# Retiming of the prologue and of the per-group attention and normalisation steps across the sync, pool, scalar and vector queues

A Trainium2 kernel in raw Bass, reviewed for correctness before it was run.

## The reference

~~~python
import numpy as np
import jax
import jax.numpy as jnp
def _softmax(x, axis=-1):
    return jax.nn.softmax(x, axis=axis)
def _gelu(x):
    return jax.nn.gelu(x, approximate=True)
def _silu(x):
    return jax.nn.silu(x)
def _sigmoid(x):
    return jax.nn.sigmoid(x)
def _layernorm(x, axis=-1, eps=1e-05):
    m = jnp.mean(x, axis=axis, keepdims=True)
    v = jnp.var(x, axis=axis, keepdims=True)
    return (x - m) / jnp.sqrt(v + eps)
def _scatter_add(tgt, idx, src, axis=0):
    return tgt.at[idx].add(src)
def _segment_sum(src, seg, n):
    return jax.ops.segment_sum(src, seg, n)
kernel_name = 'mk_recurrent_d1_jaxref_r4_18acc3'
def setup_inputs(seed: int=0):
    np.random.seed(seed)
    _w = jnp.asarray
    def _L0_attn_setup():
        import jax, jax.numpy as jnp
        import numpy as np
        B, T, V, D = (4, 512, 512, 128)
        key = jax.random.key(seed)
        ks = jax.random.split(key, 8)
        x = jax.random.normal(ks[0], (B, T, V), dtype=jnp.float32)
        Wq = 0.02 * jax.random.normal(ks[1], (V, D), dtype=jnp.float32)
        Wk = 0.02 * jax.random.normal(ks[2], (3, V, D), dtype=jnp.float32)
        Wv = 0.02 * jax.random.normal(ks[3], (3, V, D), dtype=jnp.float32)
        Wo = 0.02 * jax.random.normal(ks[4], (D, V), dtype=jnp.float32)
        Wg = 0.02 * jax.random.normal(ks[5], (V, 3), dtype=jnp.float32)
        decay_logits = jnp.array([0.0, 3.0, 5.0], dtype=jnp.float32)
        out_scale = jnp.float32(0.1)
        return {'x': x, 'Wq': Wq, 'Wk': Wk, 'Wv': Wv, 'Wo': Wo, 'Wg': Wg, 'decay_logits': decay_logits, 'out_scale': out_scale}
    _L0_attn_in = _L0_attn_setup()
    def _L0_ffn_setup():
        import jax, jax.numpy as jnp
        import numpy as np
        HIDDEN = 512
        INTER = 1376
        LUT_SIZE = 16
        def _ghost_linear(x, idx, lut):
            w = lut[idx]
            return jnp.einsum('bsh,oh->bso', x, w)
        key = jax.random.key(seed)
        k_x, k_lut, k_g, k_u, k_d = jax.random.split(key, 5)
        x = jax.random.normal(k_x, (2, 1024, HIDDEN), dtype=jnp.float32)
        lut = jax.random.normal(k_lut, (LUT_SIZE,), dtype=jnp.float32) * 0.02
        gate_idx = jax.random.randint(k_g, (INTER, HIDDEN), 0, LUT_SIZE, dtype=jnp.int32)
        up_idx = jax.random.randint(k_u, (INTER, HIDDEN), 0, LUT_SIZE, dtype=jnp.int32)
        down_idx = jax.random.randint(k_d, (HIDDEN, INTER), 0, LUT_SIZE, dtype=jnp.int32)
        return {'x': x, 'lut': lut, 'gate_idx': gate_idx, 'up_idx': up_idx, 'down_idx': down_idx}
    _L0_ffn_in = _L0_ffn_setup()
    _d = {'L0_attn_x': _L0_attn_in['x'], 'L0_attn_Wq': _L0_attn_in['Wq'], 'L0_attn_Wk': _L0_attn_in['Wk'], 'L0_attn_Wv': _L0_attn_in['Wv'], 'L0_attn_Wo': _L0_attn_in['Wo'], 'L0_attn_Wg': _L0_attn_in['Wg'], 'L0_attn_decay_logits': _L0_attn_in['decay_logits'], 'L0_attn_out_scale': _L0_attn_in['out_scale'], 'L0_ffn_lut': _L0_ffn_in['lut'], 'L0_ffn_gate_idx': _L0_ffn_in['gate_idx'], 'L0_ffn_up_idx': _L0_ffn_in['up_idx'], 'L0_ffn_down_idx': _L0_ffn_in['down_idx']}
    _x0 = _d['L0_attn_x']
    _d['L0_attn_x'] = jax.random.normal(jax.random.fold_in(jax.random.key(seed), 1), (8, 1024, 512), dtype=_x0.dtype)
    del _x0
    return _d
def reference(L0_attn_x, L0_attn_Wq, L0_attn_Wk, L0_attn_Wv, L0_attn_Wo, L0_attn_Wg, L0_attn_decay_logits, L0_attn_out_scale, L0_ffn_lut, L0_ffn_gate_idx, L0_ffn_up_idx, L0_ffn_down_idx):
    def _L0_attn_ref(x, Wq, Wk, Wv, Wo, Wg, decay_logits, out_scale):
        import jax, jax.numpy as jnp
        import numpy as np
        B, T, V, D = (4, 512, 512, 128)
        Tn = x.shape[1]
        q = x @ Wq
        gate = jax.nn.softmax(x @ Wg, axis=-1)
        pos = jnp.arange(Tn)
        diff = pos[None, :] - pos[:, None]
        causal = (diff > 0).astype(x.dtype)
        expn = jnp.maximum(diff - 1, 0).astype(x.dtype)
        blended = jnp.zeros(q.shape, dtype=x.dtype)
        for i in range(3):
            k = x @ Wk[i]
            v = x @ Wv[i]
            decay = jax.nn.sigmoid(decay_logits[i])
            w = decay ** expn * causal
            scores = jnp.einsum('btd,bsd->bts', q, k) * w[None]
            retrieved = jnp.einsum('bts,bsd->btd', scores, v)
            blended = blended + gate[..., i:i + 1] * retrieved
        return blended @ Wo * out_scale
    def _L0_ffn_ref(x, lut, gate_idx, up_idx, down_idx):
        import jax, jax.numpy as jnp
        import numpy as np
        HIDDEN = 512
        INTER = 1376
        LUT_SIZE = 16
        def _ghost_linear(x, idx, lut):
            w = lut[idx]
            return jnp.einsum('bsh,oh->bso', x, w)
        gate = _ghost_linear(x, gate_idx, lut)
        up = _ghost_linear(x, up_idx, lut)
        h = jax.nn.silu(gate) * up
        return _ghost_linear(h, down_idx, lut)
    x = L0_attn_x
    xn = _layernorm(x, axis=-1)
    s = _L0_attn_ref(xn, L0_attn_Wq, L0_attn_Wk, L0_attn_Wv, L0_attn_Wo, L0_attn_Wg, L0_attn_decay_logits, L0_attn_out_scale)
    g = _silu(_L0_ffn_ref(xn, L0_ffn_lut, L0_ffn_gate_idx, L0_ffn_up_idx, L0_ffn_down_idx))
    x = x + s * g
    return x
_drawn_inputs = setup_inputs
def setup_inputs(seed=0):
    import zlib
    import numpy as np
    out = dict(_drawn_inputs(seed))
    spreads = {}
    factors = {}
    for name, (base, spread) in spreads.items():
        noise = np.random.default_rng([zlib.crc32(name.encode()), seed]).standard_normal(out[name].shape)
        drawn = base * np.exp(spread * noise) if base else spread * noise
        out[name] = jnp.asarray(drawn.astype(out[name].dtype))
    for name, factor in factors.items():
        out[name] = (out[name] * factor).astype(out[name].dtype)
    return out
~~~

## The kernel before

This version passed the check below.

Parts that the change does not touch are left out, as marked.

~~~python
from contextlib import ExitStack
import concourse.bass as bass
from concourse import mybir
ALU = mybir.AluOpType
ACT = mybir.ActivationFunctionType
AX = mybir.AxisListType
F32 = mybir.dt.float32
F16 = mybir.dt.float16
I32 = mybir.dt.int32
RADD = bass.bass_isa.ReduceOp.add
P = 128
BANK = 512
GT = 4
GRP = GT * P
NLUT = 16
CG = 4
QR = P // CG
XP = 9
WP = 8
FP = 14
TP = 14
QP = -14
SP = -16
HP = -(5 + 2 * WP + XP)
def attention_ffn_kernel(nc, x, idx, lut, wq, wk, wv, wo, wg, decay_logits, out_scale, out):
    NTOK, V = x.shape
    D = wq.shape[1]
    NH = wk.shape[0]
    KC = V // P
    F = 1376
    FC = -(-F // P)
    FM = [min(P, F - m * P) for m in range(FC)]
    T = 1024
    NB = NTOK // T
    GPB = T // GRP
    assert GPB == 2 and KC == 4 and D == P and V == BANK and NH == 3
    NBLK = idx.shape[0]
    UNR = 3
    SLOTS = 6
    HALF = GRP // 2
    HV = V // 2
    NSET = -(-FC // 2)
    NP = 7
    NPG = NSET * NP
    MS = [[m for m in (2 * s, 2 * s + 1) if m < FC] for s in range(NSET)]
    MW = [P * len(ms) for ms in MS]
# ... lines 47 to 49 left out
    OP = [-QP, -QP, -QP - SP, XP]
    W_DOWN = 2 * KC * F
    assert NBLK * BANK >= W_DOWN + FC * V
    QKV = (1 + 2 * NH) * D + NH
    CK, CV, CGT = D, (1 + NH) * D, (1 + 2 * NH) * D
    HD = NH * D
    VB = [2, 3, 0, 1]
    TILES = [0, 2, 1, 3]
    DOWN = [3, 2, 1, 0]
    whole = W_DOWN // BANK + 1
    UNITS = [("down", b) for b in range(whole, whole + 7)]
    SETS = [5, 2, 3, 4, 1, 0]
    BASE = {}
    for s in SETS:
        if s == NSET - 1:
            BASE[s] = len(UNITS) - 1
            UNITS += [("last", 1), ("last", 0)]
        else:
            BASE[s] = len(UNITS)
            UNITS += [("quad", s, A21), ("quad", s, A22), ("quad", s, A11), ("quad", s, A12)]
    UNITS += [("down", b) for b in range(whole + 7, whole + 10)] + [("ends",)]
    NU = len(UNITS)
    EARLY = {s: n // 2 for n, s in enumerate(SETS)}
    def spans(c, col, w):
        found = []
        while w:
            n = min(w, BANK - col % BANK)
            found.append((c, col // BANK, col % BANK, n))
            c, col, w = c + n, col + n, w - n
        return found
    COLUMNS = {"ends": [(NU - 1, 0, W_DOWN, 2 * P), (NU - 1, 2 * P, (whole + 10) * BANK, 2 * P)]}
# ... lines 81 to 85 left out
    NCAST = {key: sum(len(spans(*cols[1:])) for cols in columns) for key, columns in COLUMNS.items()}
    SUM = {S1: (A21, 1, A22), S3: (A11, -1, A21), S2: (S1, -1, A11), S4: (A12, -1, S2)}
    SUMT = {T1: ("B12", "B11"), T3: ("B22", "B12"), T2: ("B22", T1), T4: ("B21", T2)}
    BANK_OF = {S1: 0, S2: 1, S3: 2, S4: 3}
    BANK_OFT = {T1: 0, T2: 1, T3: 2, T4: 3}
    PIECES = {}
    for s in SETS:
        for op, a, b in ((S4, 6, 7), (S1, 2, 3), (S3, 3, 4), (S2, 4, 5)):
            PIECES.setdefault(BASE[s] + a, []).append((s, op, 0))
            PIECES.setdefault(BASE[s] + b, []).append((s, op, 1))
    q = BASE[SETS[-2]]
    for op, a in ((T1, 4), (T3, 5), (T2, 6), (T4, 8)):
        PIECES.setdefault(q + a, []).append((None, op, 0))
        PIECES.setdefault(q + a + 1, []).append((None, op, 1))
    for p in PIECES.values():
        p.sort(key=lambda piece: -piece[2])
    ORDERED = [piece for u in range(NU) for piece in PIECES.get(u, ())]
    NTH = {piece: n for n, piece in enumerate(ORDERED)}
    BUSY = {}
    before = {}
    for n, (s, op, part) in enumerate(ORDERED):
        bank = (BANK_OFT if s is None else BANK_OF)[op]
        if part == 0:
            BUSY[s, op] = before.get(bank, 0)
        else:
            before[bank] = n + 1
    STORED, HELD = [], {}
    n = 0
    for u in UNITS:
        if u[0] == "last":
            n += 4
            for op in ((A11, A12), (A21, A22))[u[1]]:
                HELD[NSET - 1, op] = n
        else:
            n += 4 if u[0] == "ends" else 2
            if u[0] == "quad":
                HELD[u[1], u[2]] = n
        STORED.append(n)
    WRITES = {}
    for s in SETS:
        for op, u in ((A22, 1), (A11, 2), (A12, 3), (S1, 3), (S3, 4), (S2, 5), (S4, 7)):
            WRITES.setdefault(BASE[s] + u + SLOTS + 1, []).append((s, op))
    with ExitStack() as ctx:
        def sb(name, shape, dt):
            return ctx.enter_context(nc.sbuf_tensor(name, shape, dt))
        def ps(name, dt=F32):
            return ctx.enter_context(nc.psum_tensor(name, [P, BANK], dt))
        def sem(name):
            return ctx.enter_context(nc.semaphore(name))
        wd_hi = sb("wd_hi", [P, FC * V], F16)
        wd_lo = sb("wd_lo", [P, FC * V], F16)
        a_hi = sb("a_hi", [P, KC, QKV], F16)
        a_lo = sb("a_lo", [P, KC, QKV], F16)
        wo_hi = sb("wo_hi", [P, V], F16)
        wo_lo = sb("wo_lo", [P, V], F16)
        ring = sb("ring", [P, 2, NP, 2, BANK], F16)
        x_sb = sb("x_sb", [P, 2, GT, V], F32)
        xp = sb("xp", [P, 2, V], F32)
        xhat_half = sb("xhat_half", [P, GT, 2, V], F16)
        xt = sb("xt", [P, 2, 2 * KC, GRP], F16)
        xt_hi, xt_lo = xt[:, :, 0:KC], xt[:, :, KC:2 * KC]
        tt = sb("tt", [P, 4, HV], F32)
        chalf = sb("chalf", [P, 2, 2, 4 * HV], F16)
        xtc = sb("xtc", [P, 16, HALF], F16)
        q32 = sb("q32", [P, GRP], F32)
        state = sb("state", [P, HD], F32)
        faded = sb("faded", [P, HD], F32)
        mixed = sb("mixed", [P, D], F32)
# ... lines 154 to 161 left out
        fade_rows = nc.dram_tensor("fade_rows", [NH, 2 * P], F32, kind="Internal")
        codes16 = nc.dram_tensor("codes16", [NU, QR, CG * BANK], F16, kind="Internal")
        blocks = nc.dram_tensor("blocks", [NSET, NP, P, 2, BANK], F16, kind="Internal")
# ... lines 165 to 170 left out
        fade_v = sb("fade_v", [P, NH], F32)
        nhalf = sb("nhalf", [P, GT], F32)
        WO, LUT = 4, 5
        amax = sb("amax", [P, 6], F32)
        gsum = sb("gsum", [P, 5], F32)
        ebits = sb("ebits", [P, 6], I32)
        up_e = sb("up_e", [P, 6], I32)
# ... lines 178 to 188 left out
        moments = sb("moments", [P, GT, 2], F32)
        var = sb("var", [P, GT], F32)
        rstd = sb("rstd", [P, GT], F32)
        logit = sb("logit", [P, GT, NH], F32)
        lmax = sb("lmax", [P, GT], F32)
# ... lines 194 to 214 left out
        HB = FC * GRP * 2
        sizes = dict(h_hi=HB, h_lo=HB, cb=5 * BANK * 4, qk=(1 + NH) * GRP * 4, v=GT * HD * 4, vb=GT * HD * 4,
                     kn=GT * HD * 4, ph=HD * 4, bl=GRP * 4, mp=2 * HD * 4)
        build = UNR * CG * CG * BANK * 2
        region = sb("region", [P, max(sum(sizes.values()), build + KC * QKV * 4) // 4], F32)
        at = {}
# ... lines 221 to 232 left out
        XC, YC, ZC, SC = (cb[:, 0], cb[:, 1]), cb[:, 2], cb[:, 3], cb[:, 4]
# ... lines 234 to 239 left out
        vb32 = xp[:, 0, 0:HD]
        n_oh = UNR * CG * CG * BANK // 2
        onehot = region[:, 0:n_oh].bitcast(F16).rearrange("p (u j q c) -> p u j q c", u=UNR, j=CG, q=CG)
        a32 = region[:, n_oh:n_oh + KC * QKV].rearrange("p (k c) -> p k c", k=KC)
        wo32 = q32
# ... lines 245 to 248 left out
        for half in (xt[:, 1].rearrange("p k t -> p (k t)"), chalf[:, :, :, :].rearrange("p a s v -> p (a s v)")):
            codes += [half[:, n:n + CG * BANK].rearrange("p (q c) -> p q c", q=CG) for n in (0, CG * BANK)]
        assert len(codes) == SLOTS
        def landed(b):
            return 16 * (b // SLOTS + (b % SLOTS >= UNR))
        FB = [ps("F1"), ps("F2"), ps("F3"), ps("F4")]
        B = [ps("B0"), ps("B1"), ps("B2"), ps("B3")]
        LUHI = [FB[0], FB[1]]
        LULO = [FB[2], FB[3]]
        s_x = [sem("x_in0"), sem("x_in1")]
        s_y = [sem(f"y_out{t}") for t in range(GT)]
        s_first = [sem(f"first_codes{u}") for u in range(UNR)]
        s_idx = [sem(f"codes_in{u}") for u in range(SLOTS)]
        s_cast_down = sem("down_codes_cast")
        s_cast_set = {s: sem(f"set_codes_cast{s}") for s in SETS}
# ... lines 264 to 271 left out
        s_init = sem("init_step")
        s_sq = sem("squares_ready")
        s_gsum = sem("norms_ready")
        s_lscale = sem("lut_scales_ready")
        s_osc = sem("out_scale_step")
# ... lines 277 to 294 left out
        s_mv = sem("moments_done")
        s_var = sem("var_done")
        s_rstd = sem("rstd_done")
        s_xh = sem("xhat_ready")
        s_xhi = sem("xhat_hi_ready")
# ... lines 300 to 335 left out
        s_u4 = sem("u4_ready")
        s_c22 = sem("c22_ready")
        s_c12 = sem("c12_ready")
        s_c21 = sem("c21_ready")
        s_sg1 = sem("silu1_ready")
        s_sg2 = sem("silu2_ready")
        s_h1 = sem("h1_ready")
        s_h2 = sem("h2_ready")
        s_hh1 = sem("h1_hi_ready")
        s_hh2 = sem("h2_hi_ready")
        s_hl1 = sem("h1_lo_ready")
        s_hl2 = sem("h2_lo_ready")
        s_pf = sem("ffn_in_psum")
        s_pso = sem("attn_in_psum")
        s_g = sem("g_ready")
        s_y1 = sem("product_ready")
        s_yr = sem("y_ready")
        x_v = x.rearrange("(n t p) v -> n p t v", t=GT, p=P)
        out_v = out.rearrange("(n t p) v -> n p t v", t=GT, p=P)
        f_up = scale_up[:, :].bitcast(F32)
        f_down = scale_down[:, :].bitcast(F32)
        f_hf = scale_hf[:, :].bitcast(F32)
        SCORES = {2: 0, 12: 1, 24: 2, 34: 3}
        RETRIEVE = {6: 0, 17: 1, 29: 2}
        PROBS = {3: 0, 13: 1, 25: 2}
        LOWPR = {4: 0, 14: 1, 26: 2}
        MIX = {9: 0, 20: 1, 30: 2}
        MIXSUM = {10: 0, 21: 1, 31: 2}
        UPDATE = {9: 0, 18: 1, 32: 2}
        ROWS1 = {11: 0, 23: 1, 33: 2}
        ROWS2 = {12: 0, 24: 1, 34: 2}
        BLEND = {16: 0, 28: 1, 38: 2}
        EXP, GATES = 0, 4
        XHAT = {10: 0, 16: 1, 26: 2, 27: 3}
        XLOW = {11: 0, 17: 1, 27: 2, 28: 3}
        XPOSE = {15: 0, 20: 1, 31: 2, 32: 3}
        XSUM = {17: 0, 28: 1}
        XSUMHI = {18: 0, 29: 1}
        XSUMLO = {19: 0, 31: 1}
        PARTS = ((0, CK), (CK, CV), (CV, CGT), (CGT, QKV))
        NSM = 6
        NMIX = 2 * NH
        NRS = 8
        NMS = 3
        NTT = 4
        MATS = [0, 1, 2, 3, WO]
        SQUARE_AT = {6: 0, 7: 1, 8: 2, 9: 3, 10: WO}
        HIGH_AT = {18: 0, 19: 1, 21: 2, 23: 3, 25: WO}
        LOW_AT = {20: 0, 21: 1, 23: 2, 25: 3, 27: WO}
        SCALES_AT = 16
        NORM_AT = 4
        XHAT_AT = {7: 0, 9: 1, 11: 2, 13: 3}
        XLOW_AT = {8: 0, 10: 1, 12: 2, 14: 3}
        WEIGHTS_AT = {4: 0, 5: 1, 6: 2, 7: 3}
        XPOSE_AT = {16: 0, 18: 1, 20: 2, 22: 3}
        FREE = 1
        def row_group(i, g):
            return i * GPB + (GPB - 1 - g)
        def width(s):
            return 2 * MW[s]
        def held(s, op, hl):
            if s is not None:
                return (a21 if op == A21 else ring[:, s % 2, op])[:, hl, 0:width(s)]
            if op in SUMT:
                return xtc[:, 8 * hl + 2 * op:8 * hl + 2 * op + 2, :]
            k, c = 2 * (op[1] == "2"), HALF * (op[2] == "2")
            return xt[:, 0, KC * hl + k:KC * hl + k + 2, c:c + HALF]
        block = ctx.enter_context(nc.Block())
        @block.sync
        def _(sp):
            for t in range(GT):
                sp.sem_inc(s_y[t], 16 * FREE)
            for par in range(2):
                for p in range(NP):
                    sp.sem_inc(s_ring[par][p], 16 * FREE)
            sp.sem_inc(s_xtc, 32 * FREE)
            sp.dma_start(lutrow[:, :], lut.partition_broadcast(P)).then_inc(s_small, 16)
            sp.dma_start(dlog[:, :], decay_logits.partition_broadcast(P)).then_inc(s_par, 16)
            sp.dma_start(oscale[:, :], out_scale.partition_broadcast(P)).then_inc(s_par, 16)
            def load_x(par, rows):
                for t in DOWN:
# ... lines 417 to 430 left out
                sp.sem_inc(s_go, 1)
                sp.dma_start_transpose(dst, src).then_inc(done, 16)
            def transpose_x(par, j, n):
                t = TILES[j]
                sp.wait_ge(s_xlo, n)
                transpose(xt[:, par, :, t * P:(t + 1) * P], xhat_half[:, t].rearrange("p s v -> p (s v)"), s_xt[t])
            def load_codes(b):
                u = UNITS[b]
                if u[0] == "down":
                    sp.wait_ge(s_cast_down, 16 * (1 + (b >= BASE[SETS[-1]])))
                elif u[0] == "ends":
                    sp.wait_ge(s_cast_ends, 16 * NCAST["ends"])
                else:
                    s = u[1] if u[0] == "quad" else NSET - 1
                    sp.wait_ge(s_cast_set[s], 16 * NCAST[s])
                if b >= SLOTS:
                    sp.wait_ge(s_oh, CG * (b - SLOTS + 1))
                rows = codes16[b].unsqueeze(1).broadcast_to([QR, CG, CG * BANK])
                sp.dma_start(codes[b % SLOTS].rearrange("p q c -> p (q c)"), rows).then_inc(s_idx[b % SLOTS], 16)
            def write_block(s, op):
                if (s, op) in HELD:
                    sp.wait_ge(s_wst, HELD[s, op])
                else:
                    sp.wait_ge(s_sum, NTH[s, op, 1] + 1)
                w = width(s)
                sp.dma_start(blocks[s, op][:, :, 0:w], ring[:, s % 2, op, :, 0:w]).then_inc(s_wr[s % 2][op], 16)
            for b in range(UNR, NU + SLOTS + 2):
                if b < NU:
                    load_codes(b)
                if b in WEIGHTS_AT:
                    load_weights(WEIGHTS_AT[b])
                if b in XPOSE_AT:
                    transpose_x(0, XPOSE_AT[b], XPOSE_AT[b] + 1)
                for s, op in WRITES.get(b, ()):
                    write_block(s, op)
            sp.wait_ge(s_oh, CG * NU)
            def load_block(s, op):
                w = width(s)
                sp.dma_start(ring[:, s % 2, op, :, 0:w], blocks[s, op][:, :, 0:w]).then_inc(s_ring[s % 2][op], 16)
            def group(i, g, last):
                gi = i * GPB + g
                if not last:
                    nxt = row_group(i + (g + 1) // GPB, (g + 1) % GPB)
                    for t in DOWN:
                        sp.wait_ge(s_y[t], 16 * (gi + FREE))
                        sp.sem_inc(s_go, 1)
                        sp.dma_start(x_sb[:, 1 - g, t], x_v[nxt][:, t]).then_inc(s_x[1 - g], 16)
                sp.wait_ge(s_qkl, gi * (1 + NH) + 1 + NH)
                for s, half in enumerate((qk_hi, qk_lo)):
                    transpose(k_nat[:, s], half[:, 1:].rearrange("p j t -> p (j t)"), s_kn)
                def blend(n):
                    t = DOWN[n]
                    sp.wait_ge(s_rs, (gi * GT + n + 2) * NRS)
                    transpose(blend_t[:, t], mixed_half[:, n % 2].rearrange("p s d -> p (s d)"), s_bl[t])
                for n in range(NPG):
                    s, op = n // NP, n % NP
                    if s + 2 < NSET or not last:
                        sp.wait_ge(s_pp, gi * NPG + n + 1)
                        load_block((s + 2) % NSET, op)
                    if n in XPOSE and not last:
                        transpose_x(1 - g, XPOSE[n], gi * GT + GT + XPOSE[n] + 1)
                    if n in BLEND:
                        blend(BLEND[n])
                if not last:
                    for pair in range(2):
                        sp.wait_ge(s_tl, gi * 2 + pair + 1)
                        transpose(xtc[:, :, pair * P:(pair + 1) * P], chalf[:, pair].rearrange("p s v -> p (s v)"),
                                  s_xtc)
                for d, t in enumerate(DOWN):
                    if d == 1:
                        blend(GT - 1)
                    sp.wait_ge(s_yr, gi * GT + d + 1 + FREE)
                    sp.sem_inc(s_go, 1)
                    sp.dma_start(out_v[row_group(i, g)][:, t], x_sb[:, g, t]).then_inc(s_y[t], 16)
            for par in range(2):
                for p in range(NP):
                    sp.wait_ge(s_wr[par][p], 16 * NSET // 2)
            with sp.Fori(0, NB - 1) as i:
                for g in range(GPB):
                    group(i, g, False)
            for g in range(GPB):
                group(NB - 1, g, g == GPB - 1)
            for t in range(GT):
                sp.wait_ge(s_y[t], 16 * (NB * GPB + FREE))
        @block.gpsimd
        def _(pool):
            G_ = nc.gpsimd
            pool.sem_inc(s_hl1, 2 * FREE)
            pool.sem_inc(s_hl2, 2 * FREE)
            pool.sem_inc(s_tt, 2 * NTT * FREE)
            pool.sem_inc(s_ms, NMS * FREE)
            for b in range(UNR):
                rows = idx[UNITS[b][1]].rearrange("p q c -> p (q c)").unsqueeze(1).broadcast_to([QR, CG, CG * BANK])
                pool.dma_start(codes[b].rearrange("p q c -> p (q c)"), rows).then_inc(s_first[b], 16)
            def cast(u, c, col, w, done):
                for c, b, at0, n in spans(c, col, w):
                    pool.dma_start(codes16[u].rearrange("r (q c) -> (r q) c", q=CG)[:, c:c + n],
                                   idx[b].rearrange("r q c -> (r q) c")[:, at0:at0 + n]).then_inc(done, 16)
            def cast_down(b0, b1):
                u0, n = UNITS.index(("down", b0)), b1 - b0
                pool.dma_start(codes16[u0:u0 + n].rearrange("b p c -> (b p) c"),
                               idx[b0:b1].rearrange("b p q c -> (b p) (q c)")).then_inc(s_cast_down, 16)
            cast_down(whole + 3, whole + 7)
            G_.iota(pidx[:, :], pattern=[[0, 1]], base=0, channel_multiplier=1).then_inc(s_const, 1)
            G_.memset(eye4, 0.0).then_inc(s_cstep, 1)
            G_.memset(flip[:, :], 0.0).then_inc(s_cstep, 1)
            G_.memset(nhalf[:, :], -0.5).then_inc(s_cstep, 1)
            G_.memset(fade_end, 0.0).then_inc(s_cstep, 1)
            G_.memset(plus[:, :], 0.0).then_inc(s_cstep, 1)
            G_.memset(minus[:, :], 0.0).then_inc(s_cstep, 1)
            pool.wait_ge(s_cstep, 6)
            G_.affine_select(out=eye4, in_=eye4, compare_op=ALU.not_equal, fill=1.0, base=0,
                             pattern=[[-1, CG], [-CG, QR]], channel_multiplier=1).then_inc(s_const, 1)
            G_.affine_select(out=flip[:, :], in_=flip[:, :], compare_op=ALU.not_equal, fill=1.0,
                             base=-(P - 1), pattern=[[1, P]], channel_multiplier=1).then_inc(s_const, 1)
            for m, one in ((plus, 1.0), (minus, -1.0)):
                G_.affine_select(out=m[:, :], in_=m[:, :], compare_op=ALU.not_equal, fill=one, base=0,
                                 pattern=[[-1, P]], channel_multiplier=1).then_inc(s_eye, 1)
            def cast_set(s):
                for u, c, col, w in COLUMNS[s]:
                    cast(u, c, col, w, s_cast_set[s])
            cast_set(SETS[0])
            cast_set(SETS[1])
            pool.wait_ge(s_var, 2)
            G_.tensor_tensor(rstd[:, :], var[:, :], nhalf[:, :], ALU.pow).then_inc(s_rstd, 1)
            cast_set(SETS[2])
            cast_set(SETS[3])
            pool.wait_ge(s_sq, 5)
            G_.partition_all_reduce(gsum[:, :], amax[:, 0:5], P, RADD).then_inc(s_gsum, 1)
            cast_set(SETS[4])
            cast_set(SETS[5])
            cast_down(whole + 7, whole + 10)
            for u, c, col, w in COLUMNS["ends"]:
                cast(u, c, col, w, s_cast_ends)
            G_.iota(fade_s[:, :], pattern=[[0, NH]], base=0, channel_multiplier=1,
                    allow_small_or_imprecise_dtypes=True).then_inc(s_cstep, 1)
            G_.iota(fade_t[:, :], pattern=[[0, NH]], base=P - 1, channel_multiplier=-1,
                    allow_small_or_imprecise_dtypes=True).then_inc(s_cstep, 1)
            G_.memset(fade_tile[:, :], float(P)).then_inc(s_cstep, 1)
            pool.wait_ge(s_dec, 3)
            pool.wait_ge(s_cstep, 9)
            for m in (fade_t, fade_s, fade_tile):
                G_.tensor_tensor(m[:, :], decay[:, :], m[:, :], ALU.pow).then_inc(s_pow, 1)
            with nc.allow_non_contiguous_dma(reason="384 values, once"):
                pool.dma_start(fade_rows[:, P:2 * P], fade_end).then_inc(s_row, 16)
                pool.wait_ge(s_pow, 1)
                pool.dma_start(fade_rows[:, 0:P].rearrange("h t -> t h"), fade_t[:, :]).then_inc(s_row, 16)
                pool.wait_ge(s_row, 32)
                pool.dma_start(mask_up[:, :, :], bass.AP(fade_rows, 1, [[1, P], [2 * P, NH], [1, P]])).then_inc(s_mrow, 16)
            def heads(ap):
                return ap.rearrange("p (h c) -> p h c", h=NH)
            def group(i, g, last):
                gi = i * GPB + g
                if not last:
                    pool.wait_ge(s_var, 2 * gi + 4)
                    G_.tensor_tensor(rstd[:, :], var[:, :], nhalf[:, :], ALU.pow).then_inc(s_rstd, 1)
                def low1(s):
                    c, M, w = gi * NSET + s + 1, FM[MS[s][0]], len(MS[s])
                    ms = slice(2 * s, 2 * s + w)
                    pool.wait_ge(s_hh1, c)
                    G_.tensor_tensor(h_lo[0:M, ms, 0:HALF], XC[s % 2][0:M, 0:w], h_hi[0:M, ms, 0:HALF],
# ... lines 592 to 636 left out
                for n in range(NPG):
# ... lines 638 to 642 left out
                    if n in LOWPR:
                        low_probs(LOWPR[n])
                    if n in MIXSUM:
                        mix_sum(MIXSUM[n])
                    if n in XLOW and not last:
                        x_low(XLOW[n])
                    if n in XSUM and not last:
                        x_sums(XSUM[n])
                    if n in XSUMLO and not last:
                        x_sums_low(XSUMLO[n])
                low1(NSET - 1)
                low2(NSET - 1)
# ... lines 655 to 662 left out
        def _(act):
# ... lines 664 to 672 left out
            def square(n):
                if n == 0:
                    act.wait_ge(s_w, 16 * (2 + 2 * NH))
                if n == WO:
                    act.wait_ge(s_wo, 16)
                    src, dst = wo32[:, :], wo_hi[:, :]
                else:
                    src, dst = a32[:, :, slice(*PARTS[n])], a_hi[:, :, slice(*PARTS[n])]
                nc.scalar.activation(dst, src, ACT.Square, accum_out=amax[:, n:n + 1]).then_inc(s_sq, 1)
            def high(n):
                if n == 0:
                    act.wait_ge(s_scale, 2)
                if n == WO:
                    src, dst = wo32[:, :], wo_hi[:, :]
                else:
# ... lines 688 to 713 left out
            def store_sum(s, op, part):
# ... lines 715 to 717 left out
                else:
                    if part == 0 and EARLY[s]:
                        act.wait_ge(s_wr[s % 2][op], 16 * EARLY[s])
                    copy(held(s, op, part), B[BANK_OF[op]][:, 0:width(s)]).then_inc(s_sum, 1)
            for b in range(NU):
                store(b)
                if b in XHAT_AT:
                    x_high(XHAT_AT[b], XHAT_AT[b] + 1)
                for piece in PIECES.get(b, ()):
                    store_sum(*piece)
                if b in SQUARE_AT:
                    square(SQUARE_AT[b])
                if b in HIGH_AT:
                    high(HIGH_AT[b])
            act.wait_ge(s_pmask, 1)
            copy(mask[:, :, :].rearrange("p h t -> p (h t)"), B[3][:, 0:HD], scale=2.0 ** SP).then_inc(s_mask, 1)
            def group(i, g, last):
# ... lines 735 to 788 left out
                for n in range(NPG):
# ... lines 790 to 803 left out
                    if n in PROBS:
                        high_probs(PROBS[n])
                    if n in MIX:
                        mix(MIX[n])
                    if n in XHAT and not last:
                        x_high(XHAT[n], gi * GT + GT + XHAT[n] + 1)
                    if n in XSUMHI and not last:
                        act.wait_ge(s_tt, (gi * 2 + 3 + XSUMHI[n]) * NTT)
                        copy(chalf[:, XSUMHI[n], 0], tt[:, :, :].rearrange("p c v -> p (c v)")).then_inc(s_th, 1)
                high1(NSET - 1)
                high2(NSET - 1)
# ... lines 815 to 829 left out
        def _(dve):
            V_ = nc.vector
# ... lines 832 to 839 left out
            def norm(par, loads, gi):
                def aggregate(t):
                    V_.bn_aggr(moments[:, t], stats[:, t]).then_inc(s_mv, 1)
                def variance(a, b):
                    V_.tensor_scalar(var[:, a:b], moments[:, a:b, 1], 1e-5, 2.0 ** (-2 * XP), ALU.add,
                                     ALU.mult).then_inc(s_var, 1)
                n0 = gi * GT
                dve.wait_ge(s_x[par], loads)
# ... lines 848 to 860 left out
            def xhat_tile(par, gi, j):
                t = TILES[j]
                if j == 0:
                    dve.wait_ge(s_rstd, gi + 1)
                V_.tensor_scalar(xp[:, j % 2], x_sb[:, par, t], moments[:, t, 0:1], rstd[:, t:t + 1],
                                 ALU.subtract, ALU.mult).then_inc(s_xh, 1)
            def x_low(j, n):
# ... lines 868 to 870 left out
            def compare(b):
                u = b % UNR
                if b < UNR:
                    dve.wait_ge(s_first[u], 16)
                else:
                    dve.wait_ge(s_idx[b % SLOTS], landed(b))
                    dve.wait_ge(s_lu, b - UNR + 1)
                for j in range(CG):
                    V_.tensor_scalar(onehot[:, u, j], codes[b % SLOTS], code[:, j:j + 1], None,
                                     ALU.is_equal).then_inc(s_oh, 1)
            def low_part(n, order):
                dve.wait_ge(s_ahi, order + 1)
                if n == WO:
                    src, dst, hi = wo32[:, :], wo_lo[:, :], wo_hi[:, :]
                else:
# ... lines 886 to 914 left out
            step(V_.tensor_reduce(lutcol[:, :], lutpick[:, :, :], AX.X, ALU.add))
            step(V_.tensor_reduce(amax[:, LUT:LUT + 1], lutrow[:, :], AX.X, ALU.max, apply_absolute_value=True))
            exponents(amax[:, LUT:LUT + 1], slice(LUT, LUT + 1), 90.0, 165.0)
            shifted(scale_up[:, LUT:LUT + 1], up_e[:, LUT:LUT + 1], s_lscale)
            dve.wait_ge(s_lscale, 1)
# ... lines 920 to 923 left out
            for j in range(CG):
                V_.tensor_scalar(pick_hi[:, j], eye[:, :], lut_hi32[:, j:j + 1], None, ALU.mult).then_inc(s_pick, 1)
                V_.tensor_scalar(pick_lo[:, j], eye[:, :], lut_lo32[:, j:j + 1], None, ALU.mult).then_inc(s_pick, 1)
            for b in range(NU):
                compare(b)
                if b == 0:
# ... lines 930 to 932 left out
                    V_.reciprocal(decay[:, :], decay[:, :]).then_inc(s_dec, 1)
                if b == NORM_AT:
                    norm(0, 16 * GT, 0)
                if b == 2:
# ... lines 937 to 942 left out
                    shifted(scale_hf[:, :], hf_e[:, :], s_lscale)
                if b in XLOW_AT:
                    x_low(XLOW_AT[b], XLOW_AT[b] + 1)
                if b in XHAT_AT:
                    j = XHAT_AT[b]
                    if j >= 2:
                        dve.wait_ge(s_xlo, j - 1)
                    xhat_tile(0, 0, j)
                if b == SCALES_AT:
                    dve.wait_ge(s_gsum, 1)
                    exponents(gsum[:, :], slice(0, LUT), 40.0, 200.0)
                    shifted(scale_up[:, 0:LUT], up_e[:, 0:LUT], s_scale)
                    down_exponents(slice(0, LUT), FP)
                    shifted(scale_down[:, 0:LUT], down_e[:, 0:LUT], s_scale)
                if b in LOW_AT:
                    low_part(LOW_AT[b], MATS.index(LOW_AT[b]))
            V_.memset(state[:, :], 0.0).then_inc(s_st, 1)
            dve.wait_ge(s_lscale, 3)
            dve.wait_ge(s_par, 32)
            for m, n in enumerate((0, 1, 2, WO)):
                V_.tensor_scalar(oscale[:, :], oscale[:, :], f_down[:, n:n + 1], 2.0 ** OP[m], ALU.mult,
                                 ALU.mult).then_inc(s_osc, 1)
# ... lines 965 to 980 left out
            def softmax_out(gi):
# ... lines 982 to 989 left out
                V_.tensor_tensor(gate_t[:, :, :], gate[:, :, :],
                                 fade_q[:, :].unsqueeze(1).broadcast_to([P, GT, NH]), ALU.mult).then_inc(s_sm, 1)
            def rows1(gi, n):
                c0 = (gi * GT + n + 1) * NRS
                dve.wait_ge(s_ms, (gi * GT + n + 2) * NMS)
# ... lines 995 to 1003 left out
                V_.tensor_scalar(row_down[:, :], row_e[:, :], 2.0 ** 23, -TP * 2.0 ** 23, ALU.mult,
                                 ALU.add).then_inc(s_rs, 1)
            def rows2(gi, n):
                t = DOWN[n]
                c0 = (gi * GT + n + 1) * NRS
# ... lines 1009 to 1032 left out
            def group(i, g, last):
# ... lines 1034 to 1102 left out
                for n in range(NPG):
# ... lines 1104 to 1113 left out
                    if p == 3:
                        c22(s)
                    if p == 5:
                        c12(s)
                    if n == GATES:
                        softmax_out(gi)
                    if n in PROBS:
                        probs_masked(gi, PROBS[n])
                    if n in UPDATE:
                        update_state(i, g, UPDATE[n])
                    if n in ROWS1:
                        rows1(gi, ROWS1[n])
                    if n in ROWS2:
                        rows2(gi, ROWS2[n])
                    if n in XHAT and not last:
                        j = XHAT[n]
                        if j == 0:
                            dve.wait_ge(s_vbl, gi * GT + GT)
                        elif j == 2:
                            dve.wait_ge(s_tt, (gi * 2 + 3) * NTT)
                            dve.wait_ge(s_xlo, gi * GT + GT + 2)
                        xhat_tile(1 - g, gi + 1, j)
                c21(NSET - 1)
                h1(NSET - 1)
                h2(NSET - 1)
                probs_masked(gi, GT - 1)
                for d, t in enumerate(DOWN):
                    if d == 1:
                        update_state(i, g, GT - 1)
                        rows1(gi, GT - 1)
                        rows2(gi, GT - 1)
                    dve.wait_ge(s_g, gi * GT + d + 1 + FREE)
                    dve.wait_ge(s_pso, gi * GT + d + 1)
                    V_.scalar_tensor_tensor(out=g_sb[:, d % 2], in0=FB[(1, 2)[d % 2]][:, :], scalar=row_out[:, t:t + 1],
                                            in1=g_sb[:, d % 2], op0=ALU.mult, op1=ALU.mult).then_inc(s_y1, 1)
                    dve.wait_ge(s_y1, gi * GT + d + 1 + FREE)
                    V_.tensor_tensor(x_sb[:, g, t], g_sb[:, d % 2], x_sb[:, g, t], ALU.add).then_inc(s_yr, 1)
            dve.wait_ge(s_mask, 1)
            with dve.Fori(0, NB - 1) as i:
                for g in range(GPB):
                    group(i, g, False)
            for g in range(GPB):
                group(NB - 1, g, g == GPB - 1)
        @block.tensor
        def _(pe):
            T_ = nc.tensor
            def look_up(b):
                if b >= 2:
                    pe.wait_ge(s_wst, STORED[b - 2])
                u = b % UNR
                for j in range(CG):
                    pe.wait_ge(s_oh, b * CG + j + 1)
                    for pick, bank in ((pick_hi, LUHI[b % 2]), (pick_lo, LULO[b % 2])):
# ... lines 1167 to 1199 left out
            pe.wait_ge(s_eye, 2)
            for b in range(NU):
                look_up(b)
                for s, op, part in PIECES.get(b, ()):
# ... lines 1204 to 1252 left out
            def group(i, g, last):
# ... lines 1254 to 1272 left out
                def product(s, p):
# ... lines 1274 to 1300 left out
                    for n, m in enumerate(MS[s]):
                        M = FM[m]
# ... lines 1303 to 1320 left out
                for d, t in enumerate(DOWN):
# ... lines 1322 to 1330 left out
                    for k in range(FC):
                        K = FM[k]
# ... lines 1333 to 1362 left out
def kernel(**inputs):
# ... lines 1364 to 1367 left out
    B, T, V = a["attn_x"].shape
    F = a["ffn_gate_idx"].shape[0]
# ... lines 1370 to 1372 left out
    parts = [w.T.reshape(V // 128, 128, F).transpose(1, 0, 2).reshape(128, -1)
             for w in (a["ffn_gate_idx"], a["ffn_up_idx"])]
    parts.append(down.reshape(chunks, 128, V).transpose(1, 0, 2).reshape(128, -1))
    cols = sum(p.shape[1] for p in parts)
    blocks = -(-cols // 512)
# ... lines 1378 to 1388 left out
    args = [nc.dram_tensor(f"in_{k}", v.shape, mybir.dt.from_np(v.dtype), kind="ExternalInput").ap()
            for k, v in arrays.items()]
    out = nc.dram_tensor("out_y", (B * T, V), F32, kind="ExternalOutput").ap()
# ... lines 1392 to 1395 left out
~~~

## The change

The change moves work between issue slots so that engines stall less. Weight-block write-backs trail their unit by two more slots through `LAG`, and the first group's normalisation, scales and transposes start later. The pool queue issues every code-cast DMA before it stops for `rstd` and the norm reduction. In the steady loop the mix, state-update, row-scale and blend steps are respaced, and the third tile's row scaling and blend go to the group's tail.

~~~diff
--- before.py
+++ after.py
@@ -120,12 +120,13 @@
             n += 4 if u[0] == "ends" else 2
             if u[0] == "quad":
                 HELD[u[1], u[2]] = n
         STORED.append(n)
+    LAG = 3
     WRITES = {}
     for s in SETS:
         for op, u in ((A22, 1), (A11, 2), (A12, 3), (S1, 3), (S3, 4), (S2, 5), (S4, 7)):
-            WRITES.setdefault(BASE[s] + u + SLOTS + 1, []).append((s, op))
+            WRITES.setdefault(BASE[s] + u + SLOTS + LAG, []).append((s, op))
     with ExitStack() as ctx:
         def sb(name, shape, dt):
             return ctx.enter_context(nc.sbuf_tensor(name, shape, dt))
         def ps(name, dt=F32):
@@ -358,37 +359,37 @@
         SCORES = {2: 0, 12: 1, 24: 2, 34: 3}
         RETRIEVE = {6: 0, 17: 1, 29: 2}
         PROBS = {3: 0, 13: 1, 25: 2}
         LOWPR = {4: 0, 14: 1, 26: 2}
-        MIX = {9: 0, 20: 1, 30: 2}
-        MIXSUM = {10: 0, 21: 1, 31: 2}
-        UPDATE = {9: 0, 18: 1, 32: 2}
-        ROWS1 = {11: 0, 23: 1, 33: 2}
-        ROWS2 = {12: 0, 24: 1, 34: 2}
-        BLEND = {16: 0, 28: 1, 38: 2}
+        MIX = {11: 0, 18: 1, 32: 2}
+        MIXSUM = {12: 0, 20: 1, 34: 2}
+        UPDATE = {9: 0, 18: 1, 30: 2}
+        ROWS1 = {16: 0, 24: 1}
+        ROWS2 = {17: 0, 25: 1}
+        BLEND = {20: 0, 28: 1}
         EXP, GATES = 0, 4
-        XHAT = {10: 0, 16: 1, 26: 2, 27: 3}
-        XLOW = {11: 0, 17: 1, 27: 2, 28: 3}
-        XPOSE = {15: 0, 20: 1, 31: 2, 32: 3}
-        XSUM = {17: 0, 28: 1}
-        XSUMHI = {18: 0, 29: 1}
-        XSUMLO = {19: 0, 31: 1}
+        XHAT = {10: 0, 12: 1, 26: 2, 27: 3}
+        XLOW = {11: 0, 13: 1, 27: 2, 28: 3}
+        XPOSE = {15: 0, 17: 1, 31: 2, 32: 3}
+        XSUM = {16: 0, 29: 1}
+        XSUMHI = {20: 0, 33: 1}
+        XSUMLO = {22: 0, 36: 1}
         PARTS = ((0, CK), (CK, CV), (CV, CGT), (CGT, QKV))
         NSM = 6
         NMIX = 2 * NH
         NRS = 8
         NMS = 3
         NTT = 4
         MATS = [0, 1, 2, 3, WO]
         SQUARE_AT = {6: 0, 7: 1, 8: 2, 9: 3, 10: WO}
-        HIGH_AT = {18: 0, 19: 1, 21: 2, 23: 3, 25: WO}
-        LOW_AT = {20: 0, 21: 1, 23: 2, 25: 3, 27: WO}
-        SCALES_AT = 16
-        NORM_AT = 4
-        XHAT_AT = {7: 0, 9: 1, 11: 2, 13: 3}
-        XLOW_AT = {8: 0, 10: 1, 12: 2, 14: 3}
+        HIGH_AT = {20: 0, 21: 1, 23: 2, 25: 3, 27: WO}
+        LOW_AT = {22: 0, 23: 1, 25: 2, 27: 3, 29: WO}
+        SCALES_AT = 18
+        NORM_AT = 6
+        XHAT_AT = {13: 0, 14: 1, 16: 2, 17: 3}
+        XLOW_AT = {14: 0, 15: 1, 17: 2, 18: 3}
         WEIGHTS_AT = {4: 0, 5: 1, 6: 2, 7: 3}
-        XPOSE_AT = {16: 0, 18: 1, 20: 2, 22: 3}
+        XPOSE_AT = {22: 0, 23: 1, 25: 2, 26: 3}
         FREE = 1
         def row_group(i, g):
             return i * GPB + (GPB - 1 - g)
         def width(s):
@@ -453,9 +454,9 @@
                 else:
                     sp.wait_ge(s_sum, NTH[s, op, 1] + 1)
                 w = width(s)
                 sp.dma_start(blocks[s, op][:, :, 0:w], ring[:, s % 2, op, :, 0:w]).then_inc(s_wr[s % 2][op], 16)
-            for b in range(UNR, NU + SLOTS + 2):
+            for b in range(UNR, NU + SLOTS + LAG + 1):
                 if b < NU:
                     load_codes(b)
                 if b in WEIGHTS_AT:
                     load_weights(WEIGHTS_AT[b])
@@ -496,10 +497,10 @@
                         sp.wait_ge(s_tl, gi * 2 + pair + 1)
                         transpose(xtc[:, :, pair * P:(pair + 1) * P], chalf[:, pair].rearrange("p s v -> p (s v)"),
                                   s_xtc)
                 for d, t in enumerate(DOWN):
-                    if d == 1:
-                        blend(GT - 1)
+                    if d < 2:
+                        blend(GT - 2 + d)
                     sp.wait_ge(s_yr, gi * GT + d + 1 + FREE)
                     sp.sem_inc(s_go, 1)
                     sp.dma_start(out_v[row_group(i, g)][:, t], x_sb[:, g, t]).then_inc(s_y[t], 16)
             for par in range(2):
@@ -550,19 +551,19 @@
                 for u, c, col, w in COLUMNS[s]:
                     cast(u, c, col, w, s_cast_set[s])
             cast_set(SETS[0])
             cast_set(SETS[1])
-            pool.wait_ge(s_var, 2)
-            G_.tensor_tensor(rstd[:, :], var[:, :], nhalf[:, :], ALU.pow).then_inc(s_rstd, 1)
             cast_set(SETS[2])
             cast_set(SETS[3])
-            pool.wait_ge(s_sq, 5)
-            G_.partition_all_reduce(gsum[:, :], amax[:, 0:5], P, RADD).then_inc(s_gsum, 1)
             cast_set(SETS[4])
             cast_set(SETS[5])
             cast_down(whole + 7, whole + 10)
             for u, c, col, w in COLUMNS["ends"]:
                 cast(u, c, col, w, s_cast_ends)
+            pool.wait_ge(s_var, 2)
+            G_.tensor_tensor(rstd[:, :], var[:, :], nhalf[:, :], ALU.pow).then_inc(s_rstd, 1)
+            pool.wait_ge(s_sq, 5)
+            G_.partition_all_reduce(gsum[:, :], amax[:, 0:5], P, RADD).then_inc(s_gsum, 1)
             G_.iota(fade_s[:, :], pattern=[[0, NH]], base=0, channel_multiplier=1,
                     allow_small_or_imprecise_dtypes=True).then_inc(s_cstep, 1)
             G_.iota(fade_t[:, :], pattern=[[0, NH]], base=P - 1, channel_multiplier=-1,
                     allow_small_or_imprecise_dtypes=True).then_inc(s_cstep, 1)
@@ -1136,8 +1137,10 @@
                 c21(NSET - 1)
                 h1(NSET - 1)
                 h2(NSET - 1)
                 probs_masked(gi, GT - 1)
+                rows1(gi, GT - 2)
+                rows2(gi, GT - 2)
                 for d, t in enumerate(DOWN):
                     if d == 1:
                         update_state(i, g, GT - 1)
                         rows1(gi, GT - 1)
~~~

## The check

The check is the build for the chip, then a run in the instruction-level simulator with its race detector on. The run must end, and the outputs must be finite and agree with the reference within bounds. The ways it can end:

A. it passes
B. a data race: two accesses to the same memory (SBUF, PSUM or DRAM) that nothing orders, a PSUM bank conflict among them
C. a semaphore race: a wait that different increments can meet, or an increment or clear that is not ordered with a wait and can change what the wait sees
D. deadlock or hang: instructions wait on each other for ever, whether the build finds the cycle, the simulator stops, or the run times out
E. NaN or inf turns up in an output or on the way
F. wrong values: finite, but they differ from the reference by more than the check allows
G. a read of memory that was never written or still holds another tile's data, or an access out of bounds
H. the build refuses the kernel: no space, an operand or instruction that the hardware rules do not allow, or a check of the builder such as low-precision accumulation
I. the chip stops the program with an error

## The review, before the run

**Sizes.** `FC` is 11, `NSET` 6 and `whole` 22. `BASE` is {5:6, 2:9, 3:13, 4:17, 1:21, 0:25} and `NU` is 33.

**LAG and the sync loop.** The last write is `(0, S4)` at 25+7+9 = 41. The range now ends at 42, so no write is dropped.

**Write-back waits (`s_wr`).**
- Scalar waits for `16 * EARLY[s]` before it overwrites a ring slot. S1 of set 3 at unit 15 needs sync slot 18, whose `load_codes(18)` needs `compare(12)`.
- S4 of set 3 at unit 19 needs slot 22, hence `compare(16)`. S4 of set 1 at unit 27 needs slot 29, hence `compare(23)`.
- Each of these needs scalar work several units earlier than the waiter, so there is no cycle.

**First-group x path.**
- `norm` runs at 6, `rstd` after the casts, and `xhat_tile` at 13, 14, 16 and 17. `x_low` follows one unit later each time.
- Tile 2 at unit 16 waits for `s_xlo` 1, produced at 14. Tile 3 at 17 waits for 2, produced at 15. Both `xp` slots are safe.
- Transposes at 22, 23, 25 and 26 need `s_xlo` 1 to 4, finished by unit 18. T1 on the tensor engine at unit 25 needs sync slot 26, which needs only `compare(20)` and scalar stores up to unit 17.

**Scales.** Squares end at scalar unit 10. `SCALES_AT` is 18, `HIGH_AT` starts at 20 and `LOW_AT` at 22. The old two-unit offsets are kept, so these are safe.

**Steady loop.**
- Row tile 2 now runs in the vector tail after `probs_masked(gi, GT - 1)`. Its input is `mix_sum(2)` at pool slot 34.
- `blend(2)` waits `(gi*GT+4)*NRS`, which `rows2(2)` reaches before the d=0 output. `blend(3)` waits for the rows done at d=1. The order and totals of `s_rs`, `s_ms` and `s_bl` are unchanged.
- `update_state` at 9 and 30 against `mix` at 11 and 32 repeats a two-slot lead that passed before (18 against 20); at 18 both are in one slot, as at 9 before.
- `XSUM` at 16/29 follows both `xhat` tiles of each pair, and `XSUMHI` and `XSUMLO` follow it. Some waits here are not shown, which leaves a small risk of a race or a cycle.

**Pool cast DMAs: the least trusted place.** `cast_down` is called twice, for blocks 25–28 and for 29–31. Both calls end in `.then_inc(s_cast_down, 16)`.

Sync waits `16 * (1 + (b >= BASE[SETS[-1]]))`. That is 16 at units 3–6, which read the first cast, and 32 at units 29–31. The 16 is a partial count, sound only if the second DMA cannot increment until the first has landed or those waits have passed.

Before the change, `pool.wait_ge(s_sq, 5)` stood between the two calls. The fifth square is on scalar after unit 10. Unit 10 needs its codes, which sync loads after its waits at units 3–6. The second cast was therefore ordered behind every 16-wait.

Now `s_var` and `s_sq` are waited for only after `cast_down(whole + 7, whole + 10)` and the "ends" casts. The second call follows the first with only pool-local work, `s_cstep` and other DMA issues between them. No path leads from sync's wait to the second DMA's issue.

Both DMAs may be in flight together, so the count 16 can come from the second alone or from a mixture. The Trainium skill's page on DMA bandwidth and descriptors says this about sharing one semaphore between in-flight DMAs: a wait can pass before the earlier transfer has landed, and one queue does not order completions.

The long run of casts in between makes the bad order unlikely in time, but it is not an ordering. A detector that follows happens-before should report the wait on `s_cast_down`.

The other cast semaphores are safe: `s_cast_set[s]` and `s_cast_ends` are waited for at their full totals. The kernel elsewhere separates in-flight transfers with `s_first[u]`, `s_idx[slot]`, `s_wr[par][op]` and `s_bl[t]`.

**Numerics, shapes, space.** No arithmetic, buffer or shape changes.

Chances: A 0.14, B 0.07, C 0.67, D 0.07, E 0.005, F 0.02, G 0.015, H 0.005, I 0.005.

Forecast: C.

## The result

The version failed with a semaphore race.

~~~text
SemaphoreRace: Pool (I-1203) increments semaphore 115:down_codes_cast from 16 to 32 and is not ordered after SP (I-79)'s wait for it >= 16, which can be met by Pool (I-1115) (incremented it to 16) and also by this update: on hardware the wait may pass after either.
~~~

## The repair

A later version passed the same check. Against the failing version:

~~~diff
--- before.py
+++ after.py
@@ -254,19 +254,19 @@
             return 16 * (b // SLOTS + (b % SLOTS >= UNR))
         FB = [ps("F1"), ps("F2"), ps("F3"), ps("F4")]
         B = [ps("B0"), ps("B1"), ps("B2"), ps("B3")]
         LUHI = [FB[0], FB[1]]
         LULO = [FB[2], FB[3]]
         s_x = [sem("x_in0"), sem("x_in1")]
         s_y = [sem(f"y_out{t}") for t in range(GT)]
         s_first = [sem(f"first_codes{u}") for u in range(UNR)]
         s_idx = [sem(f"codes_in{u}") for u in range(SLOTS)]
-        s_cast_down = sem("down_codes_cast")
+        s_cast_down = [sem(f"down_codes_cast{n}") for n in range(2)]
         s_cast_set = {s: sem(f"set_codes_cast{s}") for s in SETS}
         s_cast_ends = sem("end_codes_cast")
         s_w = sem("qkv_in")
         s_wo = sem("wo_in")
         s_small = sem("lut_in")
         s_par = sem("parameters_in")
         s_const = sem("const_ready")
         s_eye = sem("signed_eyes_ready")
         s_cstep = sem("const_step")
@@ -432,19 +432,19 @@
                 sp.sem_inc(s_go, 1)
                 sp.dma_start_transpose(dst, src).then_inc(done, 16)
             def transpose_x(par, j, n):
                 t = TILES[j]
                 sp.wait_ge(s_xlo, n)
                 transpose(xt[:, par, :, t * P:(t + 1) * P], xhat_half[:, t].rearrange("p s v -> p (s v)"), s_xt[t])
             def load_codes(b):
                 u = UNITS[b]
                 if u[0] == "down":
-                    sp.wait_ge(s_cast_down, 16 * (1 + (b >= BASE[SETS[-1]])))
+                    sp.wait_ge(s_cast_down[b >= BASE[SETS[-1]]], 16)
                 elif u[0] == "ends":
                     sp.wait_ge(s_cast_ends, 16 * NCAST["ends"])
                 else:
                     s = u[1] if u[0] == "quad" else NSET - 1
                     sp.wait_ge(s_cast_set[s], 16 * NCAST[s])
                 if b >= SLOTS:
                     sp.wait_ge(s_oh, CG * (b - SLOTS + 1))
                 rows = codes16[b].unsqueeze(1).broadcast_to([QR, CG, CG * BANK])
                 sp.dma_start(codes[b % SLOTS].rearrange("p q c -> p (q c)"), rows).then_inc(s_idx[b % SLOTS], 16)
@@ -524,19 +524,19 @@
                 rows = idx[UNITS[b][1]].rearrange("p q c -> p (q c)").unsqueeze(1).broadcast_to([QR, CG, CG * BANK])
                 pool.dma_start(codes[b].rearrange("p q c -> p (q c)"), rows).then_inc(s_first[b], 16)
             def cast(u, c, col, w, done):
                 for c, b, at0, n in spans(c, col, w):
                     pool.dma_start(codes16[u].rearrange("r (q c) -> (r q) c", q=CG)[:, c:c + n],
                                    idx[b].rearrange("r q c -> (r q) c")[:, at0:at0 + n]).then_inc(done, 16)
             def cast_down(b0, b1):
                 u0, n = UNITS.index(("down", b0)), b1 - b0
                 pool.dma_start(codes16[u0:u0 + n].rearrange("b p c -> (b p) c"),
-                               idx[b0:b1].rearrange("b p q c -> (b p) (q c)")).then_inc(s_cast_down, 16)
+                               idx[b0:b1].rearrange("b p q c -> (b p) (q c)")).then_inc(s_cast_down[b0 > whole + 3], 16)
             cast_down(whole + 3, whole + 7)
             G_.iota(pidx[:, :], pattern=[[0, 1]], base=0, channel_multiplier=1).then_inc(s_const, 1)
             G_.memset(eye4, 0.0).then_inc(s_cstep, 1)
             G_.memset(flip[:, :], 0.0).then_inc(s_cstep, 1)
             G_.memset(nhalf[:, :], -0.5).then_inc(s_cstep, 1)
             G_.memset(fade_end, 0.0).then_inc(s_cstep, 1)
             G_.memset(plus[:, :], 0.0).then_inc(s_cstep, 1)
             G_.memset(minus[:, :], 0.0).then_inc(s_cstep, 1)
             pool.wait_ge(s_cstep, 6)
~~~

## Why

**The fault.** The pool queue casts the down-projection codes in two calls, `cast_down(whole + 3, whole + 7)` and `cast_down(whole + 7, whole + 10)`. Both end in `.then_inc(s_cast_down, 16)`, so one semaphore goes 0, 16, 32.

With `whole` = 22, the first call fills `codes16[3:7]` and the second `codes16[29:32]`. Sync waits with `sp.wait_ge(s_cast_down, 16 * (1 + (b >= BASE[SETS[-1]])))`. `BASE[SETS[-1]]` is 25, so units 3 to 6 wait for 16 and units 29 to 31 wait for 32.

The wait for 16 means "the first cast has landed" only if the second cast cannot add to the count until the first has landed or that wait has passed.

**What ordered it before.** In the passing version `pool.wait_ge(s_sq, 5)` stood between the two calls. The fifth square is issued by scalar at unit 10 (`SQUARE_AT = {6: 0, 7: 1, 8: 2, 9: 3, 10: WO}`). Unit 10 needs codes that sync loads later in its own program order than its waits at units 3 to 6. The second cast was therefore behind all four waits. Nothing at that line says so, because the wait is there for `partition_all_reduce`.

**What the change did.** It moved both the `s_var` and the `s_sq` waits below the last casts. Between the two calls the pool now has only its `iota`, its memsets, its own `pool.wait_ge(s_cstep, 6)`, `affine_select` and other cast DMAs. None of these depends on sync having passed a wait.

The message follows directly. Pool I-1115 is the increment to 16 and I-1203 the increment from 16 to 32. SP I-79 is one of the waits for 16, and I-1203 is not ordered after it.

**The repair.** All three changed lines belong to the cure:
- The declaration makes two semaphores, `down_codes_cast0` and `down_codes_cast1`.
- `s_cast_down[b0 > whole + 3]` gives the first call index 0 and the second index 1.
- `s_cast_down[b >= BASE[SETS[-1]]]` gives units 3 to 6 index 0 and units 29 to 31 index 1, each waiting for 16.

Each semaphore now receives one DMA, and 16 is its full total. No other increment can meet the wait. This cures the fault and does not merely quiet the report: the count again proves that the blocks about to be read have landed. The pool's new order of casts is kept.

The repair touches neither `LAG`, the unit tables, the steady-loop tables nor the tail rows and blends. The later version passed with all of those in place, so they had no part in the failure.

**Not settled.** The message does not say which of the four waits for 16 is I-79. Nothing shown says whether the simulator would ever have produced a wrong value from this race. Putting a wait ordered after sync's unit 6 back before the second cast should also remove the report, at the price of the stall that the change set out to avoid; this is not run.

## On a chip

It could do harm: with both casts in flight, increments from the second can bring the count to 16 before the first has fully landed, and sync could then load unwritten or partial rows of `codes16[3:7]`. The Trainium skill's page on DMA bandwidth and descriptors reports stale reads on trn2 when two in-flight DMAs share a semaphore, and says that one queue does not order completion. The many casts issued between the two make the bad timing unlikely, and no chip run is shown.

## The review in hindsight

The review forecast C and named the semaphore, both calls and the lost ordering before the run. The deciding step was to ask what had ordered the second cast in the passing version, and to follow `pool.wait_ge(s_sq, 5)` back through scalar's unit 10 to sync's waits at units 3 to 6. It then looked for any such path in the new order: "No path leads from sync's wait to the second DMA's issue."

It also kept an unlikely timing apart from an ordering: "The long run of casts in between makes the bad order unlikely in time, but it is not an ordering." The tool's message reports the same missing ordering with instruction numbers; it says nothing of how likely the timing is. Its remaining suspicion, the partly unseen steady loop, was cleared by the later version, which passed with those tables unchanged. No real flaw shows in the steps that led to the forecast.

## What to carry to other kernels

When a wait is moved on a queue that issues DMAs, list every increment between its old and new place, and ask which waits elsewhere were ordered only through it. A wait for a partial total on a shared semaphore that DMAs raise is sound only if each later increment is ordered after that wait or after all the increments that it counts. Where two DMAs may be in flight together and a wait must tell one from the other, give each its own semaphore and wait for its full count; issue order on one queue is no substitute.
